# A change to a kernel

A Trainium2 kernel in Tile. Each change is traced through the code before it is run; then its result is given, and at the end why.

## The inputs

From the reference program:

~~~python
kernel_name = 'mk_gnn_preln_d4_gnn_r16_9c8155'
~~~

The reference program's inputs, by name, type and shape:

~~~text
x: float32 [3125, 64]
src: int32 [100000]
dst: int32 [100000]
edge_attr_64: float32 [100000, 64]
L0_gnn_W: float32 [8, 64, 64]
L0_gnn_a: float32 [8, 128, 1]
L0_gnn_merge_kernel: float32 [512, 64]
L1_gnn_w1_l: float32 [64, 64]
L1_gnn_b1: float32 [64]
L1_gnn_w1_r: float32 [64, 64]
L1_gnn_w2_l: float32 [64, 64]
L1_gnn_b2: float32 [64]
L1_gnn_w2_r: float32 [64, 64]
L2_gnn_W: float32 [64, 128]
L2_gnn_b: float32 [64]
L3_gnn_W_att: float32 [64, 512]
L3_gnn_att_src: float32 [8, 64]
L3_gnn_att_dst: float32 [8, 64]
L3_gnn_bias_att: float32 [64]
L3_gnn_W1: float32 [64, 128]
L3_gnn_b1: float32 [128]
L3_gnn_W2: float32 [128, 64]
L3_gnn_b2: float32 [64]
L3_gnn_ln1_g: float32 [64]
L3_gnn_ln1_b: float32 [64]
L3_gnn_ln2_g: float32 [64]
L3_gnn_ln2_b: float32 [64]
~~~

## The kernel

This version passes the check below. Parts that the changes do not touch are left out, as marked.

~~~python
from contextlib import ExitStack, contextmanager
import concourse.bass as bass
import concourse.tile as tile
from concourse import mybir
F32 = mybir.dt.float32
BF = mybir.dt.bfloat16
F8 = mybir.dt.float8e4
I16 = mybir.dt.int16
I32 = mybir.dt.int32
AF = mybir.ActivationFunctionType
ALU = mybir.AluOpType
AX = mybir.AxisListType
PSUM = bass.MemoryType.PSUM
DRAM = bass.MemoryType.DRAM
N, E, D, H = 3125, 100000, 64, 8
P = 128
NB = 25
# ... lines 18 to 28 left out
class Nodes:
# ... lines 30 to 32 left out
    def scope(self, bufs=2):
        with self.tc.tile_pool(name="n_work", bufs=1) as self.work, \
                self.tc.tile_pool(name="n_psum", bufs=bufs, space=PSUM) as self.psum:
            yield
    def basics(self):
# ... lines 38 to 40 left out
        self.ident = pool.tile([P, P], F32, name="ident")
# ... lines 42 to 44 left out
    def load_inputs(self):
# ... lines 46 to 54 left out
        asd = self.work.tile([H, 2 * D], F32, name="asd")
# ... lines 56 to 60 left out
    def load_weights(self):
        nc, w, pool = self.nc, self.w, self.pool
        W0, a0, M0, W3, asd, L2 = self.raw
# ... lines 64 to 68 left out
        self.V0d = pool.tile([P, H, D], F32, name="v0d")
        self.U0 = pool.tile([D, 2 * H], F32, name="u0")
        self.U3 = pool.tile([D, 2 * H], F32, name="u3")
        def heads(Wt, av, U, V):
# ... lines 73 to 80 left out
            WT = self.work.tile([D, H, D], F32, name="WT")
# ... lines 82 to 132 left out
    def ln(self, out, X, relu=False, g=None, b=None):
        nc = self.nc
        s = self.work.tile([P, NB], F32, name="ln_s")
        nc.vector.tensor_reduce(s, X, axis=AX.X, op=ALU.add)
# ... lines 137 to 142 left out
        nc.scalar.activation(v, v, AF.Sqrt, bias=self.eps, scale=1.0 / D)
# ... lines 144 to 171 left out
    def scores(self, h, U, name):
        hT = self.transposed(h, D, "hT")
        asd = self.pool.tile([P, NB, 2 * H], F32, name=name)
        self.linear([(hT, U)], 2 * H, lambda b0, b1, p: self.nc.vector.tensor_copy(asd[:, b0:b1, :], p))
        return asd
    def sage(self, out, A, S, bias, relu, resid=None):
# ... lines 178 to 199 left out
    def ffn(self, X, h, ao, pool=None):
# ... lines 201 to 218 left out
class General:
    def __init__(self, tc, nodes, ins, out, ctx):
        self.tc, self.nc, self.nd, self.ins, self.out = tc, tc.nc, nodes, ins, out
        nc = self.nc
        self.pool = ctx.enter_context(tc.tile_pool(name="g_pool", bufs=1))
        self.work = ctx.enter_context(tc.tile_pool(name="g_work", bufs=2))
        self.dr = ctx.enter_context(tc.tile_pool(name="g_dram", bufs=1, space=DRAM))
        self.psum = ctx.enter_context(tc.tile_pool(name="g_psum", bufs=1, space=PSUM))
# ... lines 227 to 245 left out
    def aggregate(self, tab, gkey, okey, att, width, done):
        nc, tc, work = self.nc, self.tc, self.work
        nc.gpsimd.iota(self.iob, pattern=[[1, P]], base=0, channel_multiplier=0,
                       allow_small_or_imprecise_dtypes=True)
        with tc.For_i(0, NP, P) as b:
# ... lines 251 to 253 left out
            with tc.For_i(0, NT, TJ) as t:
# ... lines 255 to 263 left out
                for j in range(TJ):
# ... lines 265 to 268 left out
                    if att == "outer":
                        m = work.tile([P, 2, 260], F32, name="g_m")
                        for s in range(2):
# ... lines 272 to 277 left out
                            nc.tensor.matmul(acc[s][:, :260], oh, m[:, s, :], start=False, stop=False,
                                             skip_group_check=True)
# ... lines 280 to 292 left out
        nc, work = self.nc, self.work
# ... lines 294 to 319 left out
        nc, work = self.nc, self.work
# ... lines 321 to 341 left out
    def run(self):
        nc, nd, dr, pool, work = self.nc, self.nd, self.dr, self.pool, self.work
        X = pool.tile([P, NB, D], F32, name="g_X")
        h = pool.tile([P, NB, D], F32, name="g_h")
        A = pool.tile([P, NB, P], F32, name="g_A")
        O = pool.tile([P, NB, D], F32, name="g_O")
# ... lines 348 to 354 left out
        nd.ln(h, X, relu=True)
# ... lines 356 to 359 left out
        def done0(b, acc):
            agg = work.tile([P, H, D], F32, name="g_agg")
            for s in range(2):
                den = work.tile([P, 4], F32, name="g_den")
# ... lines 364 to 379 left out
        nd.ln(h, X, relu=True)
# ... lines 381 to 387 left out
        for S, bias, last in ((nd.S1, "g1b1", False), (nd.S2, "g1b2", True)):
# ... lines 389 to 396 left out
        nd.ln(h, X, relu=True)
# ... lines 398 to 402 left out
        nd.ln(h, X, relu=True)
        to_dram(h)
        asd = nd.scores(h, nd.U3, "g_asd")
# ... lines 406 to 425 left out
        def done3(b, acc):
# ... lines 427 to 433 left out
            for s in range(2):
                v = agg[:, 4 * s:4 * s + 4, :]
                nc.vector.tensor_tensor(v, v, acc[s][:, :256].rearrange("p (h f) -> p h f", h=4), ALU.add)
                den = work.tile([P, 4], F32, name="g_den")
# ... lines 438 to 440 left out
                nc.vector.tensor_tensor(v, v, den[:, :, None].to_broadcast([P, 4, D]), ALU.mult)
# ... lines 442 to 445 left out
            nc.sync.dma_start(R[bass.ds(b, P), :], o)
        self.aggregate(T, "src", "dst", "outer", 260, done3)
        nc.sync.dma_start(O, rows(R))
        nd.ffn(X, h, O)
# ... lines 450 to 452 left out
WT = 5
CAP = WT * P
SLACK = 24
ELL = 72
NS = 3136
HALVES = ((0, 384, 768, 1152, 1536), (1536, 1920, 2304, 2688, NS))
F16 = mybir.dt.float16
class Fast:
    def __init__(self, tc, nodes, ins, out, pool, dbg=None):
        self.tc, self.nc, self.nd, self.ins, self.out, self.pool = tc, tc.nc, nodes, ins, out, pool
# ... lines 463 to 477 left out
    def consts(self):
# ... lines 479 to 481 left out
        self.identb = pool.tile([P, P], BF, name="identb")
        nc.vector.tensor_copy(self.identb, self.nd.ident)
        self.iotab = self.iota(pool, [P, P], BF, "iotab", [[1, P]])
# ... lines 485 to 488 left out
        nc.vector.tensor_scalar(self.sel, s4, self.iop, None, ALU.is_equal)
    def first_edge(self, work, dn, nb):
# ... lines 491 to 493 left out
        for i in range(nb):
            nc.vector.tensor_scalar(scr, self.frow, dn[:, i:i + 1], None, ALU.is_lt, ALU.add,
                                    accum_out=cnt[:, i:i + 1])
# ... lines 497 to 501 left out
        for i in range(nb):
# ... lines 503 to 506 left out
            nc.vector.tensor_scalar(scr[:, :P], gf, dn[:, i:i + 1], None, ALU.is_lt, ALU.add,
                                    accum_out=r[:, i:i + 1])
        nc.vector.scalar_tensor_tensor(r, k, float(P), r, ALU.mult, ALU.add)
        return r
    def setup(self, work, psum):
# ... lines 512 to 530 left out
        ones = work.tile([P, P], F32, name="ones")
        nc.vector.memset(ones, 1.0)
        pr = psum.tile([P, 2, P], F32, name="cb")
        for i in range(2):
            dg = work.tile([P, P], F32, name="dg", bufs=2)
            nc.vector.tensor_scalar(dg, self.nd.ident, rw[:, i:i + 1], None, ALU.mult)
            nc.tensor.matmul(pr[:, i, :], ones, dg, start=True, stop=True)
# ... lines 538 to 540 left out
        nc.vector.tensor_scalar(p5, self.iop, float(WT), None, ALU.mult)
# ... lines 542 to 545 left out
        nc.vector.tensor_scalar(dif, dif, float(CAP), None, ALU.is_gt, ALU.max, accum_out=self.flag())
# ... lines 547 to 553 left out
    def late_setup(self, work, pool):
# ... lines 555 to 565 left out
        nc.sync.dma_start(di, self.ins["dst"])
# ... lines 567 to 572 left out
        nc.vector.tensor_scalar(bad, self.lrel, 31.0, None, ALU.is_gt, ALU.max, accum_out=self.flag())
# ... lines 574 to 576 left out
        nc.vector.tensor_scalar(bad, self.drel, 0.0, None, ALU.is_lt, ALU.max, accum_out=self.flag())
        nc.vector.tensor_scalar(bad, self.drel, 63.0, None, ALU.is_gt, ALU.max, accum_out=self.flag())
# ... lines 579 to 581 left out
        db = work.tile([112, 7, P], BF, name="db")
# ... lines 583 to 603 left out
    def count_fetch(self, b):
        nw = P // CW
        ed = self.cw.tile([P, nw, WT, 2], F32, name="ed", bufs=3)
        for i in range(nw):
            self.gather(ed[:, i].rearrange("p a b -> p (a b)"), self.lkD,
                        self.widx[:, b * nw + i:b * nw + i + 1])
        return ed
    def count_window(self, ed, key, st, i):
# ... lines 612 to 620 stand in the diff
            nc.tensor.matmul(pc.rearrange("p d h -> p (d h)"), ol[:, k, :], ky, start=k == 0, stop=k == WT - 1)
        nc.scalar.copy(st[:, :, i * CW:(i + 1) * CW], pc.rearrange("p d h -> p h d"))
    def count_post(self, b, st):
        nc = self.nc
        for k, h0 in enumerate(range(0, NB, 8)):
            n = min(8, NB - h0)
            pt = self.cpsum.tile([P, 8, P], BF, name="tr")
            for q in range(n):
                nc.tensor.transpose(pt[:, q, :], st[:, h0 + q, :], self.identb)
            m = min(n * P, NS - h0 * P)
            nc.scalar.activation(self.CT[:, b, h0 * P:h0 * P + m], pt.rearrange("p a b -> p (a b)")[:, :m],
                                 AF.Copy, saturate=False)
# ... lines 633 to 640 stand in the diff
    def clip_lists(self, asd, pool, work, psum):
        nc = self.nc
        s2 = work.tile([P, 2, 2 * H], F32, name="cl_s")
        sq = work.tile([P, NB, 2 * H], F32, name="ab0")
        nc.scalar.activation(sq, asd, AF.Square)
        for i, t in enumerate((asd, sq)):
# ... lines 647 to 662 left out
        nc.vector.reciprocal(g, g)
# ... lines 664 to 674 left out
        nc.vector.tensor_tensor(sq, asd, thr[:, None, :].to_broadcast([P, NB, 2 * H]), ALU.is_gt)
# ... lines 676 to 691 left out
        rank = work.tile([P, 2, 8], F32, name="cl_r")
# ... lines 693 to 705 left out
        for i in range(2):
            oh = work.tile([P, 8, P], F32, name="cl_oh")
            nc.vector.tensor_tensor(oh, self.iota32w[:, None, :].to_broadcast([P, 8, P]),
                                    rank[:, i, :, None].to_broadcast([P, 8, P]), ALU.is_equal)
# ... lines 710 to 733 left out
        nc.vector.tensor_tensor(self.clsel, self.iota32w[:, None, :H].to_broadcast([P, 2, H]),
                                kf[:, :, None].to_broadcast([P, 2, H]), ALU.is_equal)
# ... lines 736 to 744 left out
    def clip_sums(self, h, work, psum):
        nc = self.nc
        CG = 5 * P
        cD = self.cw.tile([P, NB, P], F8, name="s8", bufs=1).rearrange("p h d -> p (h d)")[:, :NS]
# ... lines 749 to 754 left out
        yield
# ... lines 756 to 763 left out
        nc.scalar.activation(nF, as_, AF.Exp, scale=0.8)
        nc.scalar.activation(RS, as_, AF.Exp, scale=-0.2, bias=two)
        nc.scalar.activation(nB, ad_, AF.Exp)
        nc.vector.tensor_scalar(nF, nF, -1.0, None, ALU.mult)
        nc.vector.tensor_scalar(nB, nB, -1.0, None, ALU.mult)
        tab = self.asTD.rearrange("k (g c) -> (k g) c", c=CG)
# ... lines 770 to 781 stand in the diff
            for k in range(2):
                lo, hi = max(g * CG, HALVES[k][0]), min((g + 1) * CG, HALVES[k][-1])
                if lo < hi:
                    nc.vector.scalar_tensor_tensor(u[k][:, lo - HALVES[k][0]:hi - HALVES[k][0]],
                                                   F[:, lo - g * CG:hi - g * CG], 0.0, cD[:, lo:hi],
                                                   ALU.min, ALU.mult)
            yield
        cS = self.cw.tile([P, NB, P], F8, name="s8", bufs=1)
        cv = self.CD.rearrange("b p (h d) -> (b p h) d", d=P).bitcast(I32)
        for b in range(NB):
            self.gather(cS[:, b, :].bitcast(I32), cv, self.clcnt[:, b:b + 1])
        yield
# ... lines 794 to 807 stand in the diff
                    nc.tensor.transpose(pt[:, k, :], E[:, b0 + k, :], self.nd.ident)
                nc.scalar.copy(vT[:, b0:b0 + n, :], pt[:, :n, :])
            for k in range(5):
                b = 5 * g + k
                nc.tensor.matmul(pc[:, :D], vT[:, k, :], h[:, b, :], start=b == 0, stop=b == NB - 1,
                                 skip_group_check=True)
                nc.tensor.matmul(pc[:, D:D + 1], vT[:, k, :], self.ones32[:, :1], start=False, stop=b == NB - 1,
                                 skip_group_check=True)
            yield
        cs = work.tile([P, D + 1], F32, name="cl_cs", bufs=1)
        nc.vector.tensor_copy(cs, pc[:, :D + 1])
        self.cls = work.tile([P, 3, D + 1], BF, name="cl_c3", bufs=1)
        for k in range(3):
            nc.vector.tensor_copy(self.cls[:, k, :], cs)
            if k < 2:
                nc.vector.tensor_tensor(cs, cs, self.cls[:, k, :], ALU.subtract)
        self.cloh = work.tile([P, NS], BF, name="cl_oh", bufs=1)
        for c in range(0, NS, 512):
            n = min(512, NS - c)
            nf = work.tile([P, 1], F32, name="cl_nf2", bufs=1)
            nc.vector.tensor_scalar(nf, self.clnf[:, 0:1], float(-c), None, ALU.add)
            nc.vector.tensor_scalar(self.cloh[:, c:c + n], self.iota16[:, :n], nf, None, ALU.is_equal)
        yield
# ... lines 831 to 844 stand in the diff
        with ExitStack() as ctx:
            small = ctx.enter_context(tc.tile_pool(name="l0_small", bufs=1))
            self.CT = small.tile([P, NB, NS], F8, name="CT")
            asd = small.tile([P, NB, 2 * H], F32, name="asd0")
# ... lines 849 to 854 stand in the diff
            self.cpsum = psum
            self.cw = ctx.enter_context(tc.tile_pool(name="c_work", bufs=1))
            self.mult = self.cw.tile([P, NB], F32, name="mult")
            nw = P // CW
            with nd.scope():
                nd.load_inputs()
                with tc.tile_pool(name="s_work", bufs=1) as sw:
# ... lines 862 to 866 left out
                nd.linear([(hT, nd.U0)], 2 * H, lambda b0, b1, p: nc.vector.tensor_copy(asd[:, b0:b1, :], p))
                for c in range(0, NP, 512):
# ... lines 869 to 872 left out
                    nc.scalar.copy(asT[:, :n], p[:, :n])
                    nc.sync.dma_start(self.asTD[:, c:c + n], asT[:, :n])
                nc.sync.dma_start(rows(self.asdD), asd)
                nc.sync.dma_start(rows(self.hD), h)
                a_d = asd[:, :, H:]
                ab = nd.work.tile([P, NB, 2 * H], F32, name="ab0")
                nc.scalar.activation(ab, asd, AF.Abs)
# ... lines 880 to 896 stand in the diff
                AR[u] = work.tile([P, 1600], F32, name="ar")
                n = cuts[-1] - cuts[0]
                nc.sync.dma_start(AR[u][:, :n], self.asTD[hd:hd + 1, cuts[0]:cuts[-1]].to_broadcast([P, n]))
            def width(u, i):
                cuts = HALVES[u % 2]
                return cuts[i] - cuts[0], cuts[i + 1] - cuts[i], (i % 2) * D
            def weigh(u, b):
                hd, hf = divmod(u, 2)
# ... lines 905 to 913 stand in the diff
                    else:
                        nc.gpsimd.tensor_tensor(WA[u], WA[u], w[:, KD:], ALU.add)
                return w
            def gain(u, b, w):
                n = HALVES[u % 2][-1] - HALVES[u % 2][0]
                if b == 0:
                    ACC[u] = [acc.tile([P, 512], F32, name=nm) for nm in ("num0", "num1", "den")]
                num, den = ACC[u][:2], ACC[u][2]
                last = b == NB - 1
                for i in range(4):
# ... lines 924 to 950 stand in the diff
                    f(i, slice(0, P), slice(0, 384))
                if m1 > 384:
# ... lines 953 to 1013 stand in the diff
                    f = psum.tile([P, 8, D], F32, name=nm)
# ... lines 1015 to 1028 stand in the diff
                    if b + 2 < NB:
                        eds[b + 2] = self.count_fetch(b + 2)
                    ed = eds.pop(b)
                    key = self.cw.tile([P, nw, WT], F32, name="key", bufs=2)
                    nc.vector.scalar_tensor_tensor(key, ed[:, :, :, 1], float(NB * P * b),
                                                   self.woff.to_broadcast([P, nw, WT]), ALU.subtract, ALU.subtract)
                    st[b] = self.cw.tile([P, NB, P], BF, name="st", bufs=2)
                if 0 <= b - 1 < NB:
                    post[b - 1] = self.count_post(b - 1, st.pop(b - 1))
                for i in range(nw):
                    if b < NB:
                        self.count_window(ed, key, st[b], i)
# ... lines 1041 to 1054 left out
            if "CT" in self.dbg:
                nc.sync.dma_start(self.dbg["CT"], self.CT.rearrange("p b s -> p (b s)"))
            CL = {}
# ... lines 1058 to 1060 left out
            for u in range(2 * H):
                hd, hf = divmod(u, 2)
                if u >= 2:
                    for b in range(NB):
# ... lines 1065 to 1067 left out
                        if clip is not None:
                            if next(clip, self) is self:
                                clip = None
                                for k in range(2):
                                    CL[k] = self.clip_head(k, work)
                            continue
                        if fin is None and todo:
                            fin = finish(todo.pop(0))
                        if fin is not None and b % 2 and next(fin, self) is self:
# ... lines 1077 to 1092 stand in the diff
        r = pool.tile([P, NB, D], F32, name=name + "_r")
        nc.vector.memset(xp[:, :, 3 * D:], 1.0)
        nc.scalar.copy(xp[:, :, :D], h)
        nc.vector.tensor_tensor(r, h, xp[:, :, :D], ALU.subtract)
        nc.scalar.copy(xp[:, :, D:2 * D], r)
        nc.vector.tensor_tensor(r, r, xp[:, :, D:2 * D], ALU.subtract)
        nc.scalar.copy(xp[:, :, 2 * D:3 * D], r)
        return xp
    def layer1(self, X, h, late):
        tc, nc, nd = self.tc, self.nc, self.nd
        with ExitStack() as ctx:
# ... lines 1104 to 1116 left out
            for last, (S, bias) in enumerate(((nd.S1, "g1b1"), (nd.S2, "g1b2"))):
                xp = self.parts(pool, h, "xp")
                nc.gpsimd.tensor_copy(A[:, :, D:], h)
                for b0 in range(0, NB, 2):
                    m = min(2, NB - b0)
                    if b0 == 8 and not last:
                        with tc.tile_pool(name="ls_work", bufs=1) as lw:
# ... lines 1124 to 1130 left out
                    if not last:
                        nc.vector.tensor_copy(self.deg[:, b0:b0 + m], pv[:, :, 3 * D])
                        nc.vector.tensor_scalar(self.rdeg[:, b0:b0 + m], pv[:, :, 3 * D], 1.0, None, ALU.max)
                        nc.vector.reciprocal(self.rdeg[:, b0:b0 + m], self.rdeg[:, b0:b0 + m])
                    t = work.tile([P, 2, D], F32, name="l1t")[:, :m, :]
                    nc.scalar.copy(t, pv[:, :, 2 * D:3 * D])
# ... lines 1137 to 1140 left out
                if last:
                    nd.sage(X, A, S, bias, False, resid=X)
                else:
                    nd.sage(h, A, S, bias, True)
    def layer2(self, X, h):
        tc, nc, nd = self.tc, self.nc, self.nd
        G = 4 * K
        HC = 1600
        with ExitStack() as ctx:
# ... lines 1150 to 1155 left out
            nc.scalar.copy(xq[:, :, :D], h)
            r = pool.tile([P, NB, D], F32, name="xq_r")
            nc.vector.tensor_tensor(r, h, xq[:, :, :D], ALU.subtract)
            nc.scalar.activation(xq[:, :, D:], r, AF.Copy, scale=2048.0)
            sblk = self.iota(pool, [P, NB], F32, "sblk", [[P, NB]], mult=1)
            zb = pool.tile([P, 512], BF, name="zb")
            nc.vector.memset(zb, 0.0)
            hn = pool.tile([D, 2 * HC], F32, name="hn")
            with tc.tile_pool(name="l2_psum", bufs=1, space=PSUM) as psum, \
                    tc.tile_pool(name="l2_work", bufs=4) as work:
                acc = psum.tile([P, 4, 512], F32, name="l2acc")
                for i in range(4):
                    nc.tensor.matmul(acc[:, i, :], zb[:, :P], zb, start=True, stop=False, skip_group_check=True)
                def add(msg, oh, c0, lo, hi):
                    while lo < hi:
                        c = c0 + lo
                        half, q = divmod(c, HC)
                        n = min(hi - lo, HC - q, 512 - q % 512)
                        nc.tensor.matmul(acc[half * D:half * D + D, q // 512, q % 512:q % 512 + n], msg,
                                         oh[:, lo:lo + n], start=False, stop=False, skip_group_check=True)
                        lo += n
                for g in range(NT // G):
# ... lines 1178 to 1181 left out
                    if g in self.l2pe:
# ... lines 1183 to 1185 left out
                        for b in range(NB):
                            so = work.tile([P, G * P], F16, name="l2so", bufs=3)
                            nc.vector.tensor_scalar(so, sr, sblk[:, b:b + 1], None, ALU.is_equal)
                            for i in range(G):
                                nc.tensor.matmul(pg[:, i, :], so[:, i * P:(i + 1) * P], xq[:, b, :],
                                                 start=b == 0 and i % 4 == 0, stop=b == NB - 1,
                                                 skip_group_check=True)
                        nc.scalar.copy(gt, pg[:, :, :D])
# ... lines 1194 to 1201 left out
                    nc.vector.tensor_tensor(oh, self.iota32[:, None, :].to_broadcast([P, G, D]),
                                            self.drel[:, g * G:(g + 1) * G, None].to_broadcast([P, G, D]),
                                            ALU.is_equal)
                    for i in range(G):
                        add(mt[:, i, :], oh[:, i, :], CW * ((g * G + i) // K), 0, D)
                for half in range(2):
                    for i in range(4):
                        n = min(512, HC - i * 512)
                        nc.scalar.copy(hn[:, half * HC + i * 512:half * HC + i * 512 + n],
# ... lines 1211 to 1231 left out
    def layer3(self, X, h):
        tc, nc, nd = self.tc, self.nc, self.nd
        F = D + H
# ... lines 1235 to 1237 left out
        with ExitStack() as ctx:
            pool = ctx.enter_context(tc.tile_pool(name="l3_pool", bufs=1))
            T = self.dr.tile([NP, F], F32, name="T3")
            t3 = pool.tile([P, NB, F], F32, name="t3")
            asd = pool.tile([P, NB, 2 * H], F32, name="asd3")
            with nd.scope():
                nd.ln(h, X, relu=True)
                hT = nd.transposed(h, D, "hT")
                nd.linear([(hT, nd.U3)], 2 * H, lambda b0, b1, p: nc.vector.tensor_copy(asd[:, b0:b1, :], p))
            nc.scalar.copy(t3[:, :, :D], h)
            nc.vector.tensor_copy(t3[:, :, D:], asd[:, :, :H])
# ... lines 1249 to 1254 left out
            for b in range(NB):
# ... lines 1256 to 1258 left out
                AE.append(t)
# ... lines 1260 to 1273 left out
            RT = pool.tile([P, 104, 3 * 2 * H], BF, name="RT")
# ... lines 1275 to 1277 left out
            zb = pool.tile([P, 260], BF, name="zb3")
            nc.vector.memset(zb, 0.0)
            acc = [psum.tile([P, 512], F32, name=f"l3acc{i}") for i in range(2)]
            for a in acc:
                nc.tensor.matmul(a[:, :260], zb[:, :P], zb, start=True, stop=False, skip_group_check=True)
            GT, EL, AG = {}, {}, {}
            def fetch(g):
                gt = work.tile([P, G, F], F32, name="l3g", bufs=9)
# ... lines 1286 to 1289 left out
                nc.scalar.copy(sc, gt[:, :, D:])
# ... lines 1291 to 1299 left out
            def maxima(b):
                el = EL.pop(b)
# ... lines 1302 to 1307 left out
                nc.vector.tensor_tensor(m[:, 1, :], m[:, 1, :], asd[:, b, :H], ALU.max)
                nc.vector.tensor_tensor(m[:, 1, :], m[:, 1, :], asd[:, b, H:], ALU.add)
                nc.vector.scalar_tensor_tensor(m[:, 1, :], m[:, 1, :], 0.2, m[:, 1, :], ALU.mult, ALU.max)
                nc.vector.tensor_copy(m[:, 0, :], asd[:, b, H:])
                sa = selfa[:, b, :]
                nc.vector.tensor_tensor(sa, asd[:, b, :H], asd[:, b, H:], ALU.add)
                nc.vector.scalar_tensor_tensor(sa, sa, 0.2, sa, ALU.mult, ALU.max)
                nc.vector.tensor_tensor(sa, sa, m[:, 1, :], ALU.subtract)
                nc.scalar.activation(sa, sa, AF.Exp)
                mb = work.tile([P, 3, 2 * H], BF, name="mb3")
# ... lines 1318 to 1323 left out
                for q in range(4):
                    lo, hi = max(0, 4 * b + q - 2), 4 * b + q + 2
                    rs = slice(32 * q, 32 * q + 32)
                    nc.scalar.copy(RT[rs, lo:hi, :], mbf[rs, None, :].to_broadcast([32, hi - lo, 6 * H]))
            def retire(k):
# ... lines 1329 to 1331 left out
                for s in range(2):
                    nc.scalar.copy(AG[b][q:q + 32, s, :], acc[s][q:q + 32, :260])
                    nc.tensor.matmul(acc[s][q:q + 32, :260], zb[:, :32], zb, start=True, stop=False,
                                     skip_group_check=True)
                if k % 4 == 3:
                    finish(b)
            def finish(b):
                ag = AG.pop(b)
                sl = work.tile([P, 2, 260], F32, name="sl", bufs=1)
                rd = work.tile([P, 2, 4], F32, name="rd3")
                for k in range(H):
                    s, q = divmod(k, 4)
                    nc.scalar.activation(sl[:, s, q * D:(q + 1) * D], h[:, b, :], AF.Copy,
                                         scale=selfa[:, b, k:k + 1])
                nc.scalar.copy(sl[:, :, 256:], selfa[:, b, :].rearrange("p (s q) -> p s q", s=2))
                nc.vector.tensor_tensor(ag, ag, sl, ALU.add)
                nc.vector.tensor_scalar(rd, ag[:, :, 256:], 1e-16, None, ALU.add)
                nc.vector.reciprocal(rd, rd)
                av = work.tile([P, H, D], F32, name="av", bufs=1)
                for k in range(H):
                    s, q = divmod(k, 4)
                    nc.scalar.activation(av[:, k, :], ag[:, s, q * D:(q + 1) * D], AF.Copy,
                                         scale=rd[:, s, q:q + 1])
                pt = psum.tile([P, 4, P], F32, name="l3pt")
                ak = av.rearrange("p (k hh) f -> p k (hh f)", hh=2)
                for k in range(4):
                    nc.tensor.transpose(pt[:, k, :], ak[:, k, :], nd.ident)
                aT = work.tile([P, 4, P], F32, name="aT3", bufs=1)
                nc.scalar.copy(aT, pt)
# ... lines 1361 to 1365 left out
            def attend(g):
                gt = GT.pop(g).rearrange("p (i j) f -> p i j f", j=K)
                dr_ = work.tile([P, G * P], BF, name="drow", bufs=3)
                nc.sync.dma_start(dr_, self.dmodD[:, g * G * P:(g + 1) * G * P].to_broadcast([P, G * P]))
                ot = work.tile([P, G, P], BF, name="ot3")
                nc.vector.tensor_scalar(ot.rearrange("p t e -> p (t e)"), dr_, self.iop, None, ALU.is_equal)
# ... lines 1372 to 1383 left out
                nc.vector.tensor_tensor(
                    oh.rearrange("p i j l -> p (i j) l"), self.iota32[:, None, :32].to_broadcast([P, G, 32]),
                    self.lrel[:, g * G:(g + 1) * G, None].to_broadcast([P, G, 32]), ALU.is_equal)
                o2 = work.tile([P, P], F32, name="o23")
                nc.vector.tensor_scalar(o2, self.iota16[:, :P], self.row2[:, g:g + 1], None, ALU.is_equal)
                l1 = [psum.tile([P, 512], F32, name=f"l3one{s}", bufs=2) for s in range(2)]
                for j in range(K):
                    pr = work.tile([P, GC, 2, 260], F32, name="prod", bufs=4)
                    nc.scalar.activation(pr[:, :, :, 256:],
                                         z[:, :, j, :].rearrange("p i (s h) -> p i s h", s=2), AF.Exp)
# ... lines 1394 to 1404 left out
                for s in range(2):
                    sm = work.tile([P, 260], F32, name="sum3")
                    nc.scalar.copy(sm, l1[s][:, :260])
                    nc.tensor.matmul(acc[s][:, :260], o2, sm, start=False, stop=False, skip_group_check=True)
# ... lines 1409 to 1418 left out
                    done_b += 1
                while done_g < NG and done_g < g and min(NB - 1, (64 * done_g + 87) // P) < done_b:
                    attend(done_g)
                    done_g += 1
            while retired[0] < 4 * NB:
                retire(retired[0])
# ... lines 1425 to 1431 stand in the diff
            dr = self.dr
            self.CD = dr.tile([NB, P, NB * P], F8, name="CD")
            self.CTD = dr.tile([NP, NS], F8, name="CTD")
            self.asTD = dr.tile([2 * H, NP], F32, name="asTD")
            self.asdD = dr.tile([NP, 2 * H], F32, name="asdD")
            self.hD = dr.tile([NP, D], F32, name="hD")
            self.dmodD = dr.tile([1, EP], BF, name="dmodD")
            self.srcD = dr.tile([1, EP], I16, name="srcD")
            self.lkD = dr.tile([EP + 1024, 2], F32, name="lkD")
            X = pool.tile([P, NB, D], F32, name="X")
# ... lines 1442 to 1452 left out
            with tc.tile_pool(name="late", bufs=1) as late:
# ... lines 1454 to 1462 left out
def build(tc, ins, out, dbg=None):
    nc = tc.nc
    with tc.tile_pool(name="n_pool", bufs=1) as pool:
        nd = Nodes(tc, ins, pool)
        fired = pool.tile([1, 1], I32, name="fired")
        with tc.tile_pool(name="f_pool", bufs=1) as fp:
            fast = Fast(tc, nd, ins, out, fp, dbg)
            fast.run()
            with tc.tile_pool(name="fl_psum", bufs=1, space=PSUM) as ps:
# ... lines 1472 to 1493 left out
def layout(inputs):
# ... lines 1495 to 1497 left out
    pad = np.arange(EP - E)
    src = np.concatenate([np.asarray(inputs["src"]), (N + pad % (NP - 1 - N)).astype(np.int32)])
    dst = np.concatenate([np.asarray(inputs["dst"]), (N + pad // 32).astype(np.int32)])
    tail = np.full(1024, 2 * NP, np.int32)
    a["src"] = np.ascontiguousarray(src.reshape(CH, P, K).transpose(1, 0, 2).reshape(P, NT))
    a["dst"] = np.ascontiguousarray(dst.reshape(CH, P, K).transpose(1, 0, 2).reshape(P, NT))
    a["dcjp"] = np.ascontiguousarray(a["dst"].T)
    a["scjp"] = np.ascontiguousarray(a["src"].T)
    a["dnat"] = dst.reshape(NT, P)
    a["dfirst"] = np.ascontiguousarray(dst[::P]).reshape(1, NT)
    a["sd"] = np.ascontiguousarray(np.stack([np.concatenate([src, tail]), np.concatenate([dst, tail])], 1))
    a["e"] = np.concatenate([np.asarray(inputs["edge_attr_64"]), np.zeros((EP - E, D), np.float32)])
# ... lines 1510 to 1523 left out
~~~

## The check

Each version is built for the chip and then run in the instruction-level simulator with its race detector on. The run must end, and the outputs must be finite and agree with the reference within bounds. A version can fail by a data race, a semaphore race, a deadlock, NaN or inf, wrong values, a read of memory that it has not written, or a refusal by the build. The simulator fills memory that was never written with NaN and refuses most reads of bytes that still belong to an earlier tile. Tile gives a tile its slot at its first write; tiles of one tag take their slots in the order in which the code first writes them, while other ready work may be reordered; a deadlock over slots is found when the kernel is built.

## Change 1, to the kernel above

~~~diff
--- before.py
+++ after.py
@@ -612,9 +612,8 @@
         nc, work = self.nc, self.cw
         pc = self.cpsum.tile([P, CW, NB], F32, name="cb")
         ol = work.tile([P, WT, P], BF, name="ol", bufs=3)
-        eng = nc.gpsimd if i in self.opool else nc.vector
-        eng.tensor_tensor(ol, self.iotab[:, None, :].to_broadcast([P, WT, P]),
-                          ed[:, i, :, 0:1].to_broadcast([P, WT, P]), ALU.is_equal)
+        nc.vector.tensor_tensor(ol, self.iotab[:, None, :].to_broadcast([P, WT, P]),
+                                ed[:, i, :, 0:1].to_broadcast([P, WT, P]), ALU.is_equal)
         for k in range(WT):
             ky = work.tile([P, CW * NB], BF, name="ky", bufs=5)
             nc.vector.tensor_scalar(ky, self.iota16[:, :CW * NB], key[:, i, k:k + 1], None, ALU.is_equal)
@@ -633,8 +632,9 @@
             yield
             if k == 0:
                 s8 = self.cw.tile([P, NB, P], F8, name="s8", bufs=1).rearrange("p h d -> p (h d)")
-                nc.vector.tensor_scalar(s8, st.rearrange("p h d -> p (h d)"), 0.0, None, ALU.max, ALU.max,
-                                        accum_out=self.mult[:, b:b + 1], saturate=False)
+                sv = st.rearrange("p h d -> p (h d)")
+                nc.scalar.activation(s8, sv, AF.Copy, saturate=False)
+                nc.vector.tensor_scalar(sv, sv, 0.0, None, ALU.max, ALU.max, accum_out=self.mult[:, b:b + 1])
                 nc.sync.dma_start(self.CD[b], s8)
             yield
         nc.sync.dma_start(self.CTD[b * P:(b + 1) * P, :], self.CT[:, b, :])
@@ -770,12 +770,12 @@
         u = [self.cw.tile([P, 1600], F32, name="st", bufs=2) for _ in range(2)]
         self.clu = u
         def scores(i, g):
-            r = work.tile([P, CG], F32, name="w", bufs=4)
+            r = work.tile([P, CG], F32, name="cl_r", bufs=3)
             self.gather(r, tab, self.clrow[:, i, g:g + 1])
             return r
         for g in range(5):
             r = scores(1, g)
-            F = work.tile([P, CG], F32, name="w", bufs=4)
+            F = work.tile([P, CG], F32, name="cl_r", bufs=3)
             nc.scalar.activation(F, r, AF.Exp, scale=0.8)
             nc.scalar.activation(r, r, AF.Exp, scale=-0.2, bias=two)
             nc.vector.scalar_tensor_tensor(F, F, nB, r, ALU.mult, ALU.add)
@@ -794,14 +794,14 @@
         pc = psum.tile([P, 512], F32, name="cb")
         for g in range(5):
             r = scores(0, g)
-            E = work.tile([P, 5, P], F32, name="w", bufs=4)
+            E = work.tile([P, 5, P], F32, name="cl_r", bufs=3)
             Ef = E.rearrange("p b d -> p (b d)")
             nc.scalar.activation(Ef, r, AF.Exp)
             nc.vector.scalar_tensor_tensor(Ef, r, thr, Ef, ALU.is_le, ALU.mult)
             nc.vector.tensor_scalar(Ef, Ef, nF, RS, ALU.mult, ALU.add)
             nc.vector.scalar_tensor_tensor(E, E, 0.0, cS[:, 5 * g:5 * g + 5, :], ALU.min, ALU.mult)
             yield
-            vT = work.tile([P, 5, P], F32, name="w", bufs=4)
+            vT = work.tile([P, 5, P], F32, name="cl_r", bufs=3)
             for b0, n in ((0, 4), (4, 1)):
                 pt = psum.tile([P, 4, P], F32, name="tr")
                 for k in range(n):
@@ -831,14 +831,14 @@
     def clip_head(self, hd, work):
         nc = self.nc
         cx = work.tile([P, D], F32, name="cl_hx")
-        c1 = work.tile([P, D], F32, name="cl_h1")
+        c1 = work.tile([P, 32], F32, name="cl_h1")
         sx = work.tile([P, 3, D], BF, name="cl_hs")
-        s1 = work.tile([P, 3, D], BF, name="cl_ht")
+        s1 = work.tile([P, 3, 32], BF, name="cl_ht")
         d, s = self.clsel[:, 1, hd:hd + 1], self.clsel[:, 0, hd:hd + 1]
         nc.vector.tensor_scalar(cx, self.clx, d, None, ALU.mult)
-        nc.vector.tensor_copy(c1, d.to_broadcast([P, D]))
+        nc.vector.tensor_copy(c1, d.to_broadcast([P, 32]))
         nc.vector.tensor_scalar(sx, self.cls[:, :, :D], s, None, ALU.mult)
-        nc.vector.tensor_scalar(s1, self.cls[:, :, D:].to_broadcast([P, 3, D]), s, None, ALU.mult)
+        nc.vector.tensor_scalar(s1, self.cls[:, :, D:].to_broadcast([P, 3, 32]), s, None, ALU.mult)
         return (cx, sx), (c1, s1)
     def layer0(self, X, h):
         tc, nc, nd = self.tc, self.nc, self.nd
@@ -849,6 +849,8 @@
             Bd = small.tile([P, NB, H], F32, name="Bd")
             ones = self.ones32 = small.tile([P, D], F32, name="ones32")
             nc.vector.memset(ones, 1.0)
+            ad8 = small.tile([P, NB], F32, name="ad8")
+            ad2 = small.tile([P, NB], F32, name="ad2")
             tiny = small.tile([P, 1], F32, name="tiny")
             nc.vector.memset(tiny, 1e-30)
             psum = ctx.enter_context(tc.tile_pool(name="l0_psum", bufs=1, space=PSUM))
@@ -880,17 +882,28 @@
                 f = self.flag()
                 nc.vector.tensor_reduce(f, ab, axis=AX.XY, op=ALU.max)
                 nc.vector.tensor_scalar(f, f, 3.0, None, ALU.is_gt)
+                nc.vector.tensor_scalar(ad8, asd[:, :, H], 0.8, None, ALU.mult)
+                nc.vector.tensor_scalar(ad2, asd[:, :, H], 0.2, None, ALU.mult)
                 self.clip_lists(asd, small, nd.work, nd.psum)
                 nc.scalar.activation(Bd, a_d, AF.Exp, scale=0.2)
             acc = ctx.enter_context(tc.tile_pool(name="l0_acc", bufs=2, space=PSUM))
             work = ctx.enter_context(tc.tile_pool(name="l0_work", bufs=2))
-            OT = work.tile([P, 2, 2, 448], F32, name="OT", bufs=1)
+            OT = X.rearrange("p b f -> p (b f)")
             nc.gpsimd.memset(OT, 0.0)
+            OT = [OT[:, :384], OT[:, 384:768], OT[:, 768:1152], OT[:, 1152:]]
             selb = work.tile([P, 4, D], F32, name="selb", bufs=1)
             nc.vector.tensor_copy(selb, self.sel[:, :, None].to_broadcast([P, 4, D]))
-            O = X
             AR, ACC, WA = {}, {}, {}
-            KD, KT = 6 * P, 6 * P // 4
+            KD = 6 * P
+            def rows4(u):
+                n = HALVES[u % 2][-1] - HALVES[u % 2][0]
+                t = [(j, 0, 192 * j, 192) for j in range(4)]
+                c = KD
+                for j in range(4):
+                    m = 192 if n == 1536 or j < 2 else 224
+                    t.append((j, 192, c, m))
+                    c += m
+                return t
             def load_row(u):
                 hd, hf = divmod(u, 2)
                 cuts = HALVES[hf]
@@ -905,9 +918,14 @@
                 s0, s1 = HALVES[hf][0], HALVES[hf][-1]
                 n = s1 - s0
                 w = work.tile([P, 1600], F32, name="w", bufs=4)[:, :n]
-                nc.scalar.activation(w, AR[u][:, :n], AF.Exp, bias=asd[:, b, H + hd:H + hd + 1], scale=0.8)
-                nc.vector.scalar_tensor_tensor(w, w, Bd[:, b, hd:hd + 1], self.CT[:, b, s0:s1], ALU.max, ALU.mult)
-                if u >= 2:
+                c = self.CT[:, b, s0:s1]
+                if u < 2:
+                    nc.scalar.activation(w, AR[u][:, :n], AF.Relu, bias=ad8[:, b:b + 1], scale=0.8)
+                    nc.scalar.activation(w, w, AF.Exp, bias=ad2[:, b:b + 1])
+                    nc.gpsimd.tensor_tensor(w, w, c, ALU.mult)
+                else:
+                    nc.scalar.activation(w, AR[u][:, :n], AF.Exp, bias=asd[:, b, H + hd:H + hd + 1], scale=0.8)
+                    nc.vector.scalar_tensor_tensor(w, w, Bd[:, b, hd:hd + 1], c, ALU.max, ALU.mult)
                     if b == 0:
                         WA[u] = work.tile([P, 1600 - KD], F32, name="wa")[:, :n - KD]
                         nc.gpsimd.tensor_copy(WA[u], w[:, KD:])
@@ -924,27 +942,32 @@
                     c0, m, q = width(u, i)
                     nc.tensor.matmul(num[i // 2][q:q + D, :m], h[:, b, :], w[:, c0:c0 + m],
                                      start=b == 0, stop=last and u < 2, skip_group_check=True)
-                for i in range(4):
-                    if u < 2:
-                        c0, m, _ = width(u, i)
-                    else:
-                        c0, m = i * KT, KT
-                    nc.tensor.matmul(den[32 * i:32 * i + 32, :m], ones[:, :32], w[:, c0:c0 + m],
-                                     start=b == 0, stop=last)
-            def clipped(u, dst, part, start, stop):
-                cx, sx = CL[u // 2][part]
+                for j, q, c0, m in rows4(u)[:8 if u < 2 else 4]:
+                    nc.tensor.matmul(den[32 * j:32 * j + 32, q:q + m], ones[:, :32], w[:, c0:c0 + m],
+                                     start=b == 0 and q == 0, stop=last and u < 2, skip_group_check=True)
+            def clipped(u, dst, start):
+                cx, sx = CL[u // 2][0]
                 s0 = HALVES[u % 2][0]
                 for i in range(4):
                     c0, m, q = width(u, i)
-                    o = dst[i // 2][q:q + D, :m]
-                    nc.tensor.matmul(o, cx, self.clu[u % 2][:, c0:c0 + m], start=start, stop=False,
-                                     skip_group_check=True)
+                    nc.tensor.matmul(dst[i // 2][q:q + D, :m], cx, self.clu[u % 2][:, c0:c0 + m], start=start,
+                                     stop=False, skip_group_check=True)
                 for k in range(3):
                     for i in range(4):
                         c0, m, q = width(u, i)
-                        o = dst[i // 2][q:q + D, :m]
-                        nc.tensor.matmul(o, sx[:, k, :], self.cloh[:, s0 + c0:s0 + c0 + m], start=False,
-                                         stop=stop and k == 2, skip_group_check=True)
+                        nc.tensor.matmul(dst[i // 2][q:q + D, :m], sx[:, k, :], self.cloh[:, s0 + c0:s0 + c0 + m],
+                                         start=False, stop=k == 2, skip_group_check=True)
+            def clipped1(u, den, start):
+                c1, s1 = CL[u // 2][1]
+                s0 = HALVES[u % 2][0]
+                for j, q, c0, m in rows4(u):
+                    nc.tensor.matmul(den[32 * j:32 * j + 32, q:q + m], c1, self.clu[u % 2][:, c0:c0 + m],
+                                     start=start and q == 0, stop=False, skip_group_check=True)
+                for k in range(3):
+                    for j, q, c0, m in rows4(u):
+                        nc.tensor.matmul(den[32 * j:32 * j + 32, q:q + m], s1[:, k, :],
+                                         self.cloh[:, s0 + c0:s0 + c0 + m], start=False, stop=k == 2,
+                                         skip_group_check=True)
             def both(u, f):
                 m1 = width(u, 3)[1]
                 for i in range(2):
@@ -953,61 +976,57 @@
                     f(1, slice(D, P), slice(384, m1))
             def evacuate(u):
                 num, den = ACC[u][:2], ACC[u][2]
-                first = u < 2
-                nd_ = f"ds{u}" if first else "ds"
-                dw_ = 448 if first else KT
-                ds = work.tile([P, dw_], F32, name=nd_, bufs=1)
-                if first:
-                    for i in range(4):
-                        m = width(u, i)[1]
-                        nc.scalar.copy(ds[32 * i:32 * i + 32, :m], den[32 * i:32 * i + 32, :m])
-                        if m < 448:
-                            nc.vector.memset(ds[32 * i:32 * i + 32, m:], 0.0)
-                else:
-                    nc.scalar.copy(ds, den[:, :KT])
-                if first:
-                    ns = [work.tile([P, 448], F32, name=f"nr{u}{i}", bufs=1) for i in range(2)]
-                    both(u, lambda i, r, c: nc.scalar.copy(ns[i][r, c], num[i][r, c]))
-                    num = ns
-                ACC[u] = (num, ds)
+                ns = [work.tile([P, 448], F32, name=f"nr{u}{i}", bufs=1) for i in range(2)]
+                ds = work.tile([P, 416], F32, name=f"ds{u}", bufs=1)
+                both(u, lambda i, r, c: nc.scalar.copy(ns[i][r, c], num[i][r, c]))
+                rowsof(u, lambda r, c: nc.scalar.copy(ds[r, c], den[r, c]))
+                ACC[u] = ns + [ds]
+            def rowsof(u, f):
+                f(slice(0, P), slice(0, 384))
+                if u % 2:
+                    f(slice(D, P), slice(384, 416))
             def finish(u):
                 hd, hf = divmod(u, 2)
-                num, ds = ACC.pop(u)
+                *num, den = ACC.pop(u)
+                rd = work.tile([P, 416], F32, name="rd", bufs=1)
                 if u < 2:
                     f = [psum.tile([P, 512], F32, name=nm) for nm in ("tr", "cb")]
-                    clipped(u, f, 0, True, True)
+                    clipped(u, f, True)
                     both(u, lambda i, r, c: nc.vector.tensor_tensor(num[i][r, c], num[i][r, c], f[i][r, c], ALU.add))
                     yield
+                    t = psum.tile([P, 512], F32, name="tr")
+                    clipped1(u, t, True)
+                    rowsof(u, lambda r, c: nc.vector.tensor_tensor(rd[r, c], den[r, c], t[r, c], ALU.add))
+                    rowsof(u, lambda r, c: nc.vector.tensor_scalar(rd[r, c], rd[r, c], 1e-30, None, ALU.max))
+                else:
+                    clipped1(u, den, False)
+                    wa = WA.pop(u)
+                    for j, q, c0, m in rows4(u)[4:]:
+                        nc.tensor.matmul(den[32 * j:32 * j + 32, q:q + m], ones[:, :32], wa[:, c0 - KD:c0 - KD + m],
+                                         start=False, stop=True, skip_group_check=True)
+                    rowsof(u, lambda r, c: nc.scalar.activation(rd[r, c], den[r, c], AF.Identity, bias=tiny[r]))
+                yield
+                rowsof(u, lambda r, c: nc.vector.reciprocal(rd[r, c], rd[r, c]))
+                yield
                 f = [psum.tile([P, 512], F32, name=nm) for nm in ("tr", "cb")]
-                clipped(u, f, 1, True, False)
-                if u < 2:
-                    for i in range(4):
-                        _, m, q = width(u, i)
-                        nc.tensor.matmul(f[i // 2][q:q + D, :m], selb[:, i, :], ds[:, :m], start=False, stop=True,
-                                         skip_group_check=True)
-                else:
-                    for j in range(4):
-                        q = j // 2 * D
-                        nc.tensor.matmul(f[0][q:q + D, j % 2 * KT:j % 2 * KT + KT], selb[:, j, :], ds,
-                                         start=False, stop=True, skip_group_check=True)
-                    wa = WA.pop(u)
-                    for i in (2, 3):
-                        c0, m, q = width(u, i)
-                        nc.tensor.matmul(f[1][q:q + D, :m], ones, wa[:, c0 - KD:c0 - KD + m], start=False, stop=True,
-                                         skip_group_check=True)
-                rd = [work.tile([P, 448], F32, name=f"rd{i}", bufs=1) for i in range(2)]
-                both(u, lambda i, r, c: nc.scalar.activation(rd[i][r, c], f[i][r, c], AF.Identity, bias=tiny[r]))
+                for j, q, c0, m in rows4(u):
+                    i = q > 0
+                    d = j // 2 * D
+                    o = j % 2 * 192 if m == 192 else j % 2 * 224
+                    nc.tensor.matmul(f[i][d:d + D, o:o + m], selb[:, j, :], rd[:, q:q + m], start=True, stop=True)
+                rn = [work.tile([P, 448], F32, name=f"rn{i}", bufs=1) for i in range(2)]
+                both(u, lambda i, r, c: nc.scalar.copy(rn[i][r, c], f[i][r, c]))
                 yield
-                both(u, lambda i, r, c: nc.vector.reciprocal(rd[i][r, c], rd[i][r, c]))
-                both(u, lambda i, r, c: nc.vector.tensor_tensor(rd[i][r, c], num[i][r, c], rd[i][r, c], ALU.mult))
+                both(u, lambda i, r, c: nc.vector.tensor_tensor(rn[i][r, c], num[i][r, c], rn[i][r, c], ALU.mult))
                 yield
                 f = [psum.tile([P, 512], F32, name=nm) for nm in ("tr", "cb")]
                 for i in range(4):
                     _, m, q = width(u, i)
-                    nc.tensor.matmul(f[i // 2][q:q + D, :m], nd.V0d[q:q + D, hd, :], rd[i // 2][q:q + D, :m],
+                    nc.tensor.matmul(f[i // 2][q:q + D, :m], nd.V0d[q:q + D, hd, :], rn[i // 2][q:q + D, :m],
                                      start=True, stop=True)
                 yield
-                both(u, lambda i, r, c: nc.vector.tensor_tensor(OT[r, hf, i, c], OT[r, hf, i, c], f[i][r, c], ALU.add))
+                both(u, lambda i, r, c: nc.vector.tensor_tensor(OT[2 * hf + i][r, c], OT[2 * hf + i][r, c], f[i][r, c],
+                                                                ALU.add))
             def close(hf):
                 ov = O[:, 12 * hf:12 * hf + 12, :].rearrange("p (i q k) f -> p i q k f", q=2, k=3)
                 for q, nm in enumerate(("tr", "cb")):
@@ -1015,14 +1034,13 @@
                     rs = slice(q * D, q * D + D)
                     for i in range(2):
                         for k in range(3):
-                            nc.tensor.transpose(f[:, 3 * i + k, :], OT[rs, hf, i, k * P:k * P + P], nd.ident[rs, rs])
+                            nc.tensor.transpose(f[:, 3 * i + k, :], OT[2 * hf + i][rs, k * P:k * P + P], nd.ident[rs, rs])
                     nc.vector.tensor_copy(ov[:, :, q], f[:, :6, :].rearrange("p (i k) f -> p i k f", k=3))
                     if hf and q:
-                        nc.tensor.transpose(f[:D, 6, :], OT[rs, 1, 1, 384:448], nd.ident[rs, rs])
+                        nc.tensor.transpose(f[:D, 6, :], OT[3][rs, 384:448], nd.ident[rs, rs])
                         nc.vector.tensor_copy(O[:D, NB - 1, :], f[:D, 6, :])
             for u in range(2):
                 load_row(u)
-            nc.vector.memset(O[64:, NB - 1, :], 0.0)
             st, post, W = {}, {}, {}
             for b in range(NB + 2):
                 if b < NB:
@@ -1077,16 +1095,19 @@
                             fin = None
                     if hf and hd + 1 < H:
                         CL[hd + 1] = self.clip_head(hd + 1, work)
-                    clipped(u, ACC[u][:2], 0, False, True)
-                evacuate(u)
+                    clipped(u, ACC[u][:2], False)
+                else:
+                    evacuate(u)
                 if u == 0:
                     load_row(2)
                 todo.append(u)
+            O = work.tile([P, NB, D], F32, name="w", bufs=4)
+            nc.vector.memset(O[D:, NB - 1, :], 0.0)
             close(0)
             for _ in finish(todo.pop()):
                 pass
             close(1)
-            nc.vector.scalar_tensor_tensor(O, O, 0.2, O, ALU.mult, ALU.max)
+            nc.vector.scalar_tensor_tensor(X, O, 0.2, O, ALU.mult, ALU.max)
     def parts(self, pool, h, name):
         nc = self.nc
         xp = pool.tile([P, NB, 3 * D + 1], BF, name=name)
@@ -1425,7 +1446,6 @@
                 retired[0] += 1
     def run(self):
         tc, nc, nd, pool = self.tc, self.nc, self.nd, self.pool
-        self.opool = ()
         self.l2pe = set(range(1, 49, 3))
         self.dr = tc.tile_pool(name="f_dram", bufs=1, space=DRAM)
         with self.dr as self.dr:
~~~

### Trace

1. Hunks in order.
   - `count_window`: `ol` is always built on `nc.vector`; `self.opool` is dropped here and in `run`.
   - `count_post`: `s8` is written by a ScalarE Copy; the row maximum into `self.mult` becomes an in-place VectorE op on `st`.
   - `clip_sums`: `r`, `F`, `E`, `vT` move from tag `w` (4 slots) to `cl_r` (3 slots of 640 fp32).
   - `clip_head`: `c1` and `s1` shrink to 32 columns.
   - `layer0` setup: new `ad8` and `ad2`; `OT` becomes four views of `X`; `KT` goes and `rows4` arrives.
   - `weigh`: for `u < 2`, Relu, Exp, then a GpSimd multiply.
   - `gain`, `clipped`, `clipped1`: `den` is laid out as two column groups in four 32-row quadrants.
   - `evacuate` only for `u < 2`; `rowsof`; `finish` takes the reciprocal before spreading it with `selb`, through `rd` [P,416] and `rn0`/`rn1`.
   - `close` and the tail: `O` becomes a `w` tile; the result goes to `X`.

2. `count_window` and `count_post`. No printed line still names `opool`. The Copy reads `sv` before the in-place maximum writes it. Counts are not negative, so the maximum with 0.0 leaves their values alone, and the transposes read `st` earlier in the code. `accum_out` is the same fp32 column. Closed by the order of the two lines.

3. Tag `cl_r`. `clip_lists` also names a tile `cl_r`, but it is given `nd.work`, whose scope is closed before `l0_work` opens. In the second loop `r`, `E` and `vT` fill three slots. The next `r` needs the first `r` released, and its last reader is `scalar_tensor_tensor(Ef, r, thr, ...)`, which needs no later `cl_r` tile. No cycle over slots.

4. Space in `l0_work` and `small`. Gone: `OT` 7168, `ds0`+`ds1` 3584, `ds` 768, `rd0`+`rd1` 3584, and 640 from the smaller `cl_h1`/`cl_ht` at two slots: 15744 bytes. Added: `ds0`+`ds1` 3328, `rd` 1664, `rn0`+`rn1` 3584, `cl_r` 7680, `ad8`+`ad2` 200: 16456. Growth is about 0.7 KiB; the total cannot be formed from the printed lines.

5. `weigh` for `u < 2`. Relu gives max(0.8(as+ad), 0); the Exp with bias 0.2ad gives max(exp(0.8as+ad), exp(0.2ad)), the value of the old Exp and maximum with `Bd`. Head 0 is the only head, and `asd[:, :, H]` is its column. The GpSimd multiply has only SBUF operands (`w`, `CT`), so the PSUM restriction is not met.

6. `rows4`. For n = 1536: columns 0, 192, 384, 576 with m = 192 at q = 0; then 768, 960, 1152, 1344 with m = 192 at q = 192. For n = 1600 the second group is 768 (192), 960 (192), 1152 (224), 1376 (224), ending at 1600. So quadrants 0 and 1 hold columns 0:384, and quadrants 2 and 3 hold 0:416 when `u` is odd. `rowsof` says the same: `f(slice(D, P), slice(384, 416))` only for odd `u`.

7. Written-bits of `den`. At b = 0 the q = 0 matmul of each j has start and clears that quadrant of the bank; the Trainium skill on PSUM gives the zero region as bank × written quadrants. For `u < 2` the q = 192 matmuls then find clear bits and overwrite. For `u >= 2` the q = 192 columns are first reached in `clipped1(u, den, False)`: overwrite, then three `s1` terms and `wa` accumulate. `wa[:, c0 - KD:c0 - KD + m]` runs from 0 to 832 for odd `u`, the width of `WA`. Does the Identity read unwritten PSUM? Its regions are those of step 6, all written.

8. PSUM slots. Three tags with two slots make 6 banks, plus `tr` and `cb`. `den` of u = 2 is now held until `finish(2)`. The printed yields make 19 calls of `clip`; `finish(0)` then starts at u = 2, b = 19, and `finish(2)` gets its first call at u = 3, b = 23, the rest in u = 4. Can `gain(4, 0)`, waiting for the slots of u = 2, block it? `finish(2)` needs `tr`, `cb`, `rd` and `rn`, none produced by `gain(4, ...)`, and it uses no `w` tile. Other ready work may pass, so no cycle appears. By u = 15 only 15 remains in `todo`.

9. `evacuate`, for u = 0 and 1. `ds` gets `den` over the `rowsof` regions. For u = 1, `ds` rows 0 to 63 of columns 384:416 stay unwritten. The removed code padded: `nc.vector.memset(ds[32 * i:32 * i + 32, m:], 0.0)`. Does anything read the unpadded part of `ds`? The add into `rd` goes through `rowsof`, so `ds` is read only where written.

10. `rd` in `finish`. Writers: the add, the max and the reciprocal (or the Identity and the reciprocal), each through `rowsof`. For odd `u` they write [0:128, 0:384] and [64:128, 384:416]. No other printed line writes `rd`; nothing writes rows 0 to 63 of columns 384:416.
    Reader: `nc.tensor.matmul(f[i][d:d + D, o:o + m], selb[:, j, :], rd[:, q:q + m], start=True, stop=True)`. For even `u` every m is 192, so it reads at most column 384: clean. For u = 1, j = 2 it has q = 192 and m = 224, so it reads `rd[:, 192:416]` on all 128 partitions. That includes 64 × 32 elements no instruction wrote; j = 3 does the same.
    Does the zero weight of `selb` excuse it? The operand is still streamed over the full contraction, and zero times NaN is NaN. Could older bytes be there validly? `rd` has one slot, but each `finish` makes a new tile, and no `finish` writes that corner. `l0_work` opens after the `nd.scope()` and `s_work` pools close, so the bytes are either another tile's or never written. The fault is met at the first odd finish, u = 1, on every schedule.

11. The rest of `finish`. `selb` outputs at o = 0/192 or 0/224 with d = 0/64 match the `width` layout. The second start in the same quadrants clears bits only, and the first data stay.

12. `OT` and `O`. The views are 384, 384, 384 and 448 columns of `X`; `OT[3][rs, 384:448]` fits. `O` is covered by blocks 0 to 23, `O[:D, NB - 1]` and the memset of `O[D:, NB - 1]`. `X` is rewritten only after the transposes have fed `O`, so that dependency is on the tile.

13. Weighing. The arithmetic, accumulation bits, slots and new views hold on the printed lines. The one certain fault is step 10: `rd` is spread by a matmul over all 128 partitions while its ragged columns 384:416 are written only on partitions 64 to 127. The forecast is a refused read of unwritten or stale bytes at `finish(1)`; should the bytes be merely NaN-filled, the same read would show as NaN in `f[1]`, which makes E the second choice.

Verdict before the run: it reads memory that it has not written, or goes out of bounds (chance of passing: 4 in 100).

### Result

The version read memory that it had not written, or went out of bounds.

~~~text
RuntimeError: Attempt to read data for sbuf tensor rd_7742 (id: 1579) accessed memory that's partially uninitialized
~~~

## Trying a fix

Step 10 found it: the message's `rd_7742` is the [P, 416] tile `rd` of `finish`, "partially uninitialized" in rows 0 to 63 of columns 384:416. The `selb` matmuls with q = 192 and m = 224 read them. The repair tried here gives these 64 × 32 elements a finite value.

~~~diff
--- before.py
+++ after.py
@@ -990,4 +990,6 @@
                 *num, den = ACC.pop(u)
                 rd = work.tile([P, 416], F32, name="rd", bufs=1)
+                if u % 2:
+                    nc.vector.memset(rd[:D, 384:], 0.0)
                 if u < 2:
                     f = [psum.tile([P, 512], F32, name=nm) for nm in ("tr", "cb")]
~~~

For odd `u` the memset and the two `rowsof` regions cover all of `rd`; for even `u` no read passes column 384. The zeros meet what are likely zero weights in `selb` and add nothing. The memset becomes the first write of `rd`, so it waits only for the previous finish's `selb` reads. No space is added, and the build was already reached and passed. What remains is a wrong value or read in later, not yet simulated lines. Chance of passing: 87 in 100.

The patched version passed the check.

The run confirms that the unwritten corner of `rd` was the fault and that no other stopped the check; the patched version was not run on a chip. The patch cures it and gives up nothing of the change, at the price of one small memset per odd `finish`. Zero weights in `selb` remain a guess at a left-out line. Another place to mend is the matmul for j = 2 and 3, which could likely take only partitions 64 to 127 of `selb` and `rd`.

## Why change 1 failed

The rule that a read operand must be fully written, whatever weight it meets, comes from the check. Before the change, `nc.vector.memset(ds[32 * i:32 * i + 32, m:], 0.0)` padded `ds` before its spreading matmul. On a chip, leftover NaN or inf bytes would poison the sum and finite ones would not, if the weights there are zero (not run).

The trace in hindsight. One sentence is false: step 2 says that the transposes read `st` earlier in the code, which holds only for k = 0; the `if k == 0:` block stands inside the loop over `k`, so the transposes of k = 1 to 3 come after the in-place maximum. It does no harm, as the maximum with 0.0 leaves counts that are not negative unchanged, which step 2 also says. Step 10 decided it, and step 9 had cleared `ds` by the same comparison. The recounts hold: 64 × 32 elements, 15744 against 16456 bytes, and 832 columns of `wa`. The first result settles one doubt: the read itself is refused, as partially uninitialized, before any NaN shows. The patched version passed, so the slots and space of steps 3, 4 and 8 held in the build and the run. Step 8's call count and `todo` schedule still lean on lines left out of the loop over `b`.

To carry over. When a change spreads a ragged tile through a matmul over all partitions, compare the rectangle the matmul streams with the union of the regions its writers cover. A zero weight does not excuse an unwritten corner, and a removed padding memset is one place to look.
